# A change to a kernel

A Trainium2 kernel in raw Bass. Each change is traced through the code before it is run; then its result is given, and at the end why.

## The inputs

From the reference program:

~~~python
kernel_name = 'mk_decoder_preln_d2_seqx_r4_e06c68'
~~~

The reference program's inputs, by name, type and shape:

~~~text
x: float32 [16, 128, 256]
ctx_1024: float32 [16, 128, 256]
L0_attn_w_q: float32 [256, 1024]
L0_attn_w_k: float32 [256, 1024]
L0_attn_w_v: float32 [256, 1024]
L0_attn_w_u: float32 [1024, 256]
L0_attn_b_u: float32 [256]
L0_xattn_in_proj_w: float32 [768, 256]
L0_xattn_in_proj_b: float32 [768]
L0_xattn_out_proj_w: float32 [256, 256]
L0_xattn_out_proj_b: float32 [256]
L0_ffn_gamma: float32 [256]
L0_ffn_beta: float32 [256]
L0_ffn_w_q: float32 [2048, 256]
L0_ffn_keys: float32 [8, 64, 2, 128]
L0_ffn_key_in: float32 [4096, 256]
L0_ffn_key_out: float32 [4096, 256]
L1_attn_Wq: float32 [256, 256]
L1_attn_bq: float32 [256]
L1_attn_Wk: float32 [256, 256]
L1_attn_bk: float32 [256]
L1_attn_Wv: float32 [256, 256]
L1_attn_bv: float32 [256]
L1_attn_Wo: float32 [256, 256]
L1_attn_bo: float32 [256]
L1_attn_g: float32 [16]
L1_attn_Wg1: float32 [128, 256]
L1_attn_bg1: float32 [128]
L1_attn_Wg2: float32 [16, 128]
L1_attn_bg2: float32 [16]
L1_xattn_W: float32 [256, 256]
L1_xattn_b: float32 [256]
L1_ffn_gate_w: float32 [16, 256]
L1_ffn_expert_bias: float32 [16]
L1_ffn_w_gate: float32 [16, 256, 256]
L1_ffn_w_up: float32 [16, 256, 256]
L1_ffn_w_down: float32 [16, 256, 256]
L1_ffn_shared_gate_w: float32 [256, 256]
L1_ffn_shared_up_w: float32 [256, 256]
L1_ffn_shared_down_w: float32 [256, 256]
~~~

## The kernel

This version passes the check below. Parts that the changes do not touch are left out, as marked.

~~~python
from contextlib import ExitStack
import concourse.bass as bass
from concourse import mybir
P = 128
D = 256
KD = D // P
NB = 16
PAIRS = NB // 2
NH = 16
UNITS = 8
LN_EPS = 1e-5
NEG = -1.0e30
# ... lines 13 to 22 left out
        self.sem, self.per = sem, per
# ... lines 24 to 26 left out
    def __init__(self, sem, per=None, ahead=0):
        self.sem, self.per, self.ahead, self.i, self.k = sem, per, ahead, 0, 0
# ... lines 29 to 36 left out
class Scope:
    def __init__(self, nc, ctx, tag):
        self.nc, self.ctx, self.tag, self.sems, self.counted = nc, ctx, tag, [], []
    def sb(self, name, shape, dt=F32):
        return self.ctx.enter_context(self.nc.sbuf_tensor(f"{self.tag}_{name}", shape, dt))
    def ps(self, name, shape, dt=F32):
        return self.ctx.enter_context(self.nc.psum_tensor(f"{self.tag}_{name}", shape, dt))
    def sem(self, name):
        sem = self.ctx.enter_context(self.nc.semaphore(f"{self.tag}_{name}"))
        self.sems.append(sem)
        return sem
# ... lines 48 to 51 left out
        for sem in self.sems:
# ... lines 53 to 59 left out
class LayerNorm:
# ... lines 61 to 77 left out
    def statistics(self, dve, n):
# ... lines 79 to 82 left out
        for b in range(2):
            last = dve.bn_stats(self.stats[:, b, :], self.x[:, bass.ds(2 * n + b, 1), :].rearrange("p a d -> p (a d)"))
# ... lines 85 to 97 left out
    def apply(self, dve, n):
# ... lines 99 to 101 left out
        for b in range(2):
            last = dve.tensor_scalar(self.xn[:, b, :], self.x[:, bass.ds(2 * n + b, 1), :].rearrange("p a d -> p (a d)"),
                                     self.mv[:, b, 0:1], self.rstd[:, b:b + 1], ALU.subtract, ALU.mult)
        last.then_inc(self.xn_ready, 1)
    def transposed(self, pe, bank, ident, n, one=None):
# ... lines 107 to 112 left out
class HeadAttention:
    def __init__(self, s, head_dim, ident, mask, attnT, gated=False, vector_copies=()):
        self.ident, self.mask, self.attnT, self.vector_copies = ident, mask, attnT, vector_copies
# ... lines 116 to 121 left out
        self.score_bank = [s.ps(f"score{n}", [P, 512]) for n in range(2)]
        self.probT_bank = [s.ps(f"probT_bank{n}", [P, 512]) for n in range(2)]
        self.out_bank = s.ps("out_bank", [P, 512])
# ... lines 125 to 139 left out
    def pe_scores(self, pe, i, u, par, scores, first=False):
# ... lines 141 to 170 left out
        before = self.probT_ready[u % 2]
# ... lines 172 to 175 left out
    def copy_probT(self, eng, i, u, copy):
        eng.wait_ge(self.transposed.sem, self.transposed.at(i, u + 1))
        eng.wait_ge(self.weighted.sem, self.weighted.at(i, max(u - 1, 0)))
        copy(self.probT[:, u % 2, :], self.probT_bank[u % 2][:, :]).then_inc(self.probT_ready[u % 2].sem, 1)
# ... lines 180 to 194 left out
    def copy_out(self, copy, eng, i, c):
        eng.wait_ge(self.weighted.sem, self.weighted.at(i, (c + 1) * self.chunk_units))
        dst = self.attnT(c)
        copy(dst, self.out_bank[:, 0:dst.shape[1]]).then_inc(self.out_ready.sem, 1)
# ... lines 199 to 213 left out
    def add_bias(self, pool, i, x, bias, ln):
        pool.wait_ge(ln.xn_ready, i + 1)
        pair = x[:, bass.ds(2 * i, 2), :]
# ... lines 217 to 225 left out
    def dve_residual(self, dve, i, x):
        dve.wait_ge(self.projected, i + 1)
        dve.wait_ge(self.bias_added.sem, self.bias_added.at(i, 1))
        pair = x[:, bass.ds(2 * i, 2), :]
# ... lines 230 to 234 left out
    def on_act(self, act, i, before, after):
        for u in range(UNITS):
# ... lines 237 to 241 left out
            if u not in self.vector_copies:
                self.copy_probT(act, i, u, act.copy)
# ... lines 244 to 248 left out
    def on_dve(self, dve, i, par, before, after, gate=None):
# ... lines 250 to 268 left out
def stage_causal_attention(nc, x, ident, ones_row, ident_bf, mask_bf, half_mask, x_in, w_q, w_k, w_v, w_u, b_u):
    HD = 64
    HW = NH * HD
# ... lines 272 to 275 left out
    with ExitStack() as ctx:
        s = Scope(nc, ctx, "a0")
        w_nat = s.sb("w_nat", [P, 3, KD, HW])
        w = [s.sb(f"w_{part}", [P, 3, KD, HW], F32R) for part in ("high", "low")]
        wu = s.sb("wu", [P, MT, D])
        bu = s.sb("bu", [P, D])
        xnT = [s.sb(f"xnT_{part}", [P, KD, 2 * P], F32R) for part in ("high", "low")]
# ... lines 283 to 299 left out
        def _(sp):
            x_tiles = x_in.rearrange("b t d -> t b d")
            sp.dma_start(x[:, 0:4, :], x_tiles[:, 0:4, :]).then_inc(x_loaded, 16)
            for m, src in enumerate((w_q, w_k, w_v)):
                sp.dma_start(w_nat[:, m, :, :], src.rearrange("(k p) n -> p k n", p=P)).then_inc(loaded, 16)
# ... lines 305 to 318 left out
        def _(pe):
            def produce(n, r):
# ... lines 321 to 325 left out
                elif r < 10:
                    which = 0 if r < 6 else 1
                    for m in range(2):
                        t = 2 * ((r - 2) % 4) + m
                        for k in range(KD):
                            last = split_product(pe, bank[:, m * 256:(m + 1) * 256],
                                                 [part[:, which, k, t * P:(t + 1) * P] for part in w],
                                                 [part[:, k, :] for part in xnT], k == 0, k == KD - 1)
                else:
                    b, half = (r - 10) // 2, (r - 10) % 2
                    for k in range(KD):
                        last = split_product(pe, bank[:, :], [part[:, k, b * P:(b + 1) * P] for part in xnT],
# ... lines 338 to 380 left out
        def empty(eng, n, r, par, scaled_copy):
# ... lines 382 to 384 left out
            if r < 2:
                high = scaled_copy(xnT[0][:, :, r * P:(r + 1) * P], bank[:, 0:2 * P].rearrange("p (k t) -> p k t", k=KD), 1.0)
                if r == 0:
                    high.then_inc(xn_high.sem, 1)
                    return
                xn_links.begin(n)
                xn_links.link(eng, high)
# ... lines 392 to 404 left out
        def low_part(dve, r):
            return dve.tensor_tensor(xnT[1][:, :, r * P:(r + 1) * P],
                                     ring.bank[r][:, 0:2 * P].rearrange("p (k t) -> p k t", k=KD),
                                     xnT[0][:, :, r * P:(r + 1) * P], ALU.subtract)
# ... lines 409 to 413 left out
        def _(act):
# ... lines 415 to 418 left out
            for m in range(3):
                act.copy(w[0][:, m, :, :], w_nat[:, m, :, :]).then_inc(high_ready, 1)
# ... lines 421 to 432 left out
        def _(dve):
# ... lines 434 to 440 left out
            for r in range(1, SLOTS, 2):
# ... lines 442 to 444 left out
                if r == 1:
                    ln.apply(dve, 1)
                    for m in range(3):
                        dve.wait_ge(high_ready, m + 1)
                        dve.tensor_tensor(w[1][:, m, :, :], w_nat[:, m, :, :], w[0][:, m, :, :], ALU.subtract) \
# ... lines 450 to 478 left out
class Ring:
    def __init__(self, s, slots):
        self.bank = [s.ps(f"ring{n}", [P, 512]) for n in range(2)]
# ... lines 482 to 495 left out
def pairs_by_two(eng):
    with eng.Fori(0, PAIRS // 2 - 1) as h:
        for par in range(2):
            yield 2 * h + par, par
    for par in range(2):
        yield PAIRS - 2 + par, par
def pairs_but_last(eng):
    with eng.Fori(0, PAIRS - 1) as i:
# ... lines 504 to 510 left out
class Turner:
    def __init__(self, s, banks, ident, name="w"):
        self.banks, self.ident, self.jobs = banks, ident, []
# ... lines 514 to 516 left out
    def weight(self, w, wT, tiles):
        for k in range(KD):
            for t in range(0, tiles, 4):
                m = min(4, tiles - t)
                self.jobs.append(([w[:, t + j, k * P:(k + 1) * P] for j in range(m)], wT[:, k, t * P:(t + m) * P]))
    def on_pe(self, pe):
        for n, (blocks, _) in enumerate(self.jobs):
            pe.wait_ge(self.copied[n % 2], n // 2)
            at = 0
            for b in blocks:
# ... lines 527 to 530 left out
    def _copy(self, eng, copy, parity):
        for n, (blocks, dst) in enumerate(self.jobs):
            if n % 2 == parity:
                eng.wait_ge(self.turned[parity], n // 2 + 1)
                cols = sum(b.shape[0] for b in blocks)
                copy(dst, self.banks[parity][:, 0:cols]).then_inc(self.copied[parity], 1)
    def on_act(self, act):
        self._copy(act, act.copy, 0)
    def on_dve(self, dve):
        self._copy(dve, dve.tensor_copy, 1)
    def split_on_act(self, act):
        for n, (_, (high, _)) in enumerate(self.jobs):
            act.wait_ge(self.turned[n % 2], n // 2 + 1)
            act.copy(high, self.banks[n % 2][:, :]).then_inc(self.high_copied, 1)
    def split_on_dve(self, dve):
        for n, (_, (high, low)) in enumerate(self.jobs):
            dve.wait_ge(self.high_copied, n + 1)
            dve.tensor_tensor(low, self.banks[n % 2][:, :], high, ALU.subtract).then_inc(self.copied[n % 2], 1)
# ... lines 549 to 560 left out
        last = pe.matmul(dst, rows(k), w(k), start=(k == 0), stop=(k == KD - 1))
    return last
class TurnRing:
    def __init__(self, s, order, turns_before):
        self.order, self.turns_before = order, turns_before
        self.slot = {name: (bank, lead) for name, bank, lead in order}
        self.bank = [s.ps(f"ring{n}", [P, 512]) for n in range(2)]
        self.produced = [s.counting(f"produced{n}", 0) for n in range(2)]
        self.emptied = [s.counting(f"emptied{n}", 0) for n in range(2)]
    def _earlier(self, turn, name):
        bank, count = self.slot[name][0], 0
        for t in range(-self.turns_before, turn + 1):
            for other, at, lead in self.order:
                if t == turn and other == name:
# ... lines 575 to 600 left out
def stage_chunked_attention(nc, x, ident, head_mask, ctx_in, w_in, b_in, w_out, b_out):
# ... lines 602 to 606 left out
    with ExitStack() as ctx:
        s = Scope(nc, ctx, "x0")
        w_nat = s.sb("w_nat", [P, 8, D])
        w_couples = s.sb("w_couples", [P, 2, D])
        wT = s.sb("wT", [P, KD, 8 * P])
# ... lines 612 to 618 left out
        xnT = s.sb("xnT", [P, KD, 2 * P])
# ... lines 620 to 628 left out
        score = s.ps("score", [P, 2, 512])
        turned_bank = [s.ps(f"turned{n}", [P, 512]) for n in range(2)]
        out = [s.ps(f"out{n}", [P, 512]) for n in range(2)]
# ... lines 632 to 634 left out
        turner.weight(w_nat[:, 0:6, :], wT, 6)
        for block in range(KD):
            turner.jobs.append(([w_couples[:, t, block * P:(block + 1) * P] for t in range(2)], wT[:, block, NO:NO + D]))
# ... lines 638 to 661 left out
        def _(sp):
            pair = ctx_in.rearrange("b t d -> t b d")
            sp.dma_start(w_nat[:, 0:6, :], w_in.rearrange("(t p) n -> p t n", p=P)).then_inc(loaded, 16)
            sp.dma_start(w_nat[:, 6:8, :], w_out.rearrange("(t p) n -> p t n", p=P)).then_inc(loaded, 16)
# ... lines 666 to 674 left out
            with sp.Fori(0, PAIRS - 1) as n:
                ring.wait_filled(sp, n, "ctx", -2)
                sp.dma_start(ctx_sb[:, :, :], pair[:, bass.ds(2 * n + 2, 2), :]).then_inc(ctx_loaded, 16)
            sp.wait_ge(ctx_loaded, 16 * PAIRS)
        @block.gpsimd
        def _(pool):
# ... lines 681 to 689 left out
            for t in range(2):
                pool.tensor_copy(w_couples[:, t, :].rearrange("p (n a d) -> p n a d", n=COUPLES, a=2),
                                 w_nat[:, 6 + t, :].rearrange("p (a n d) -> p n a d", a=2, n=COUPLES)).then_inc(coupled, 1)
            ln.root(pool, 1)
            for i, _ in pairs_by_two(pool):
                pool.wait_ge(ln.xn_ready, i + 1)
                pair = x[:, bass.ds(2 * i, 2), :]
# ... lines 697 to 700 left out
        def _(pe):
            def produce(i, name):
# ... lines 703 to 714 left out
                elif name == "values":
                    for c in range(4):
                        for k in range(KD):
                            for a in range(2):
                                last = pe.matmul(bank[CHUNK * a:CHUNK * (a + 1), c * P:(c + 1) * P],
                                                 ctxT[:, k, c * CHUNK:(c + 1) * CHUNK],
                                                 wT[:, k, NV + a * P:NV + (a + 1) * P], start=(k == 0),
                                                 stop=(k == KD - 1), skip_group_check=True)
                else:
                    w0, act = (NK, ctxT) if name == "keys" else (NQ, xnT)
                    for m in range(KD):
                        for k in range(KD):
                            last = pe.matmul(bank[:, m * 256:(m + 1) * 256], wT[:, k, w0 + m * P:w0 + (m + 1) * P],
# ... lines 728 to 747 left out
            def turn(i, b):
# ... lines 749 to 767 left out
            def project(i, b):
                pe.wait_ge(normed.sem, normed.at(i, b + 1))
                for k in range(KD):
                    last = pe.matmul(out[b][:, 0:D], attnT[:, b, k, :], wT[:, k, NO:NO + D], start=(k == 0),
# ... lines 772 to 791 left out
            for i, _ in pairs_by_two(pe):
                scores(i, 1, 0)
                turn(i, 0)
# ... lines 795 to 802 left out
                turn(i, 1)
# ... lines 804 to 816 left out
        def _(act):
            def empty(i, name):
# ... lines 819 to 822 left out
                if name in ("xn", "ctx"):
                    dst = xnT if name == "xn" else ctxT
                    last = act.copy(dst[:, :, :].rearrange("p k t -> p (k t)"), bank[:, :])
# ... lines 826 to 840 left out
            def copy_turned(i, b):
                for bank in range(2):
                    act.wait_ge(turned.sem, turned.at(i, 2 * b + bank + 1))
                    act.copy(probT[:, 4 * bank:4 * bank + 4, :].rearrange("p c q -> p (c q)"), turned_bank[bank][:, :]) \
# ... lines 845 to 865 left out
        def _(dve):
            def shift(i, b):
# ... lines 868 to 873 left out
                dve.tensor_tensor(prob[:, :, :], by_head, top[:, :].unsqueeze(2).broadcast_to([P, NH, CHUNK]),
                                  ALU.subtract).then_inc(shifted.sem, 1)
# ... lines 876 to 882 left out
            def add_residual(i, b):
                dve.wait_ge(projected.sem, projected.at(i, b + 1))
                dve.wait_ge(bias_added, i + 1)
                tile = x[:, bass.ds(2 * i + b, 1), :].rearrange("p a d -> p (a d)")
# ... lines 887 to 923 left out
def stage_gated_attention(nc, x, ident, head_mask, w_q, b_q, w_k, b_k, w_v, b_v, w_o, b_o, g_in, w_g1, b_g1, w_g2, b_g2,
# ... lines 925 to 930 left out
    with ExitStack() as ctx:
        s = Scope(nc, ctx, "a1")
        w_nat = s.sb("w_nat", [P, 9, D])
        wT = s.sb("wT", [P, KD, 9 * P])
# ... lines 935 to 941 left out
        xnT = [s.sb(f"xnT{n}", [P, KD, 2 * P]) for n in range(2)]
# ... lines 943 to 961 left out
        score = [s.ps(f"score{n}", [P, 2, 512]) for n in range(2)]
        out = [s.ps(f"out{n}", [P, 512]) for n in range(2)]
# ... lines 964 to 967 left out
        turner.weight(w_nat, wT, 9)
        turner.jobs.append(([wg2[:, :]], wg2T[:, :]))
        w_loaded = s.sem("w_loaded")
# ... lines 971 to 995 left out
        def _(sp):
            for n, w in enumerate((w_q, w_k, w_v, w_o)):
                sp.dma_start(w_nat[:, 2 * n:2 * n + 2, :], w.rearrange("(t p) n -> p t n", p=P)).then_inc(w_loaded, 16)
            sp.dma_start(w_nat[:, 8, :], w_g1).then_inc(w_loaded, 16)
            sp.dma_start(wg2[:, :], w_g2).then_inc(w_loaded, 16)
# ... lines 1001 to 1011 left out
        def _(pool):
# ... lines 1013 to 1025 left out
            def add_bias(n):
                pool.wait_ge(ln.xn_ready, n + 1)
                pair = x[:, bass.ds(2 * n, 2), :]
# ... lines 1029 to 1041 left out
        def _(pe):
            def produce(i, name, par):
# ... lines 1044 to 1049 left out
                elif name in ("qk0", "qk1"):
                    b = int(name[2])
                    last = token_major(pe, bank[:, :], lambda k: xnT[par][:, k, b * P:(b + 1) * P],
                                       lambda k: wT[:, k, NQ:NQ + 2 * D])
                elif name == "hidden":
                    for k in range(KD):
                        last = pe.matmul(bank[:, 0:2 * P], wT[:, k, NG:NG + GH], xnT[par][:, k, :],
# ... lines 1057 to 1063 left out
                elif name == "values":
                    for b in range(2):
                        last = token_major(pe, bank[:, b * D:(b + 1) * D],
                                           lambda k: xnT[par][:, k, b * P:(b + 1) * P],
                                           lambda k: wT[:, k, NV:NV + D])
# ... lines 1069 to 1099 left out
            def project(i, b):
                pe.wait_ge(normed.sem, normed.at(i, b + 1))
                for t in range(KD):
                    last = pe.matmul(out[b][:, 0:D], attnT[:, b, t, :], wT[:, t, NO:NO + D], start=(t == 0),
# ... lines 1104 to 1106 left out
            pe.wait_ge(w_loaded, N_WEIGHTS * 16)
# ... lines 1108 to 1144 left out
        def _(act):
            def empty(i, name, n, par):
# ... lines 1147 to 1149 left out
                if name == "xn":
                    last = act.copy(xnT[par][:, :, :].rearrange("p k t -> p (k t)"), bank[:, :])
# ... lines 1152 to 1191 left out
        def _(dve):
# ... lines 1193 to 1238 left out
            def add_residual(i, b):
                dve.wait_ge(projected.sem, projected.at(i, b + 1))
                dve.wait_ge(bias_added, i + 1)
                tile = x[:, bass.ds(2 * i + b, 1), :].rearrange("p a d -> p (a d)")
# ... lines 1243 to 1287 left out
class LateInputs:
    NE = 16
    HID = 256
    def __init__(self, s, ctx_in, w_in, b_in, gate_w, gate_b, s_gate, s_up, s_down):
        self.ctx_in, self.w_in, self.b_in, self.gate_w, self.gate_b = ctx_in, w_in, b_in, gate_w, gate_b
        self.shared = (s_gate, s_up, s_down)
        self.w_nat = s.sb("aligned_w", [P, 2, D])
# ... lines 1295 to 1297 left out
        self.gw = s.sb("gw", [self.NE, D])
        self.gb_row = s.sb("gb_row", [1, self.NE])
        self.gate_bias = s.sb("gate_bias", [P, self.NE])
        self.experts_w = s.sb("experts_w", [P, 6, D])
        self.xnT = [s.sb(f"xnT_{part}", [P, KD, NB * P], F32R) for part in ("high", "low")]
        self.wT = [s.sb(f"wT0_{part}", [P, 3, KD, self.HID], F32R) for part in ("high", "low")]
# ... lines 1304 to 1308 left out
    def take_bank(self, s):
        self.route_bank = s.ps("route", [P, NB, 2, self.NE])
    def load(self, sp):
        pairs = self.ctx_in.rearrange("b t d -> t b d")
        sp.dma_start(self.w_nat[:, :, :], self.w_in.rearrange("(t p) n -> p t n", p=P)).then_inc(self.loaded, 16)
# ... lines 1314 to 1319 left out
        for m, w in enumerate(self.shared):
            sp.dma_start(self.experts_w[:, 2 * m:2 * m + 2, :], w.rearrange("(t p) n -> p t n", p=P)) \
                .then_inc(self.shared_loaded, 16)
def stage_aligned_attention(nc, x, ident, ones_row, late):
    SLOTS = 3
    NE = late.NE
    with ExitStack() as ctx:
        s = Scope(nc, ctx, "x1")
        w_nat, bias, ctx_next, ctx_all = late.w_nat, late.bias, late.ctx_next, late.ctx_all
# ... lines 1329 to 1331 left out
        xnT = s.sb("xnT", [P, KD, 2 * P])
# ... lines 1333 to 1336 left out
        gate_parts = s.sb("gate_parts", [P, KD, 2, NE], F32R)
# ... lines 1338 to 1341 left out
        score_bank = s.ps("score", [P, 512])
        turn_bank = s.ps("turn", [P, 512])
        out_bank = s.ps("out", [P, 2 * D])
        next_bank = s.ps("next", [P, 512])
        loaded, ctx_loaded = late.loaded, late.ctx_loaded
# ... lines 1347 to 1367 left out
        shared_banks = (turn_bank, out_bank, score_bank)
        block = s.block()
        @block.sync
        def _(sp):
            ctx_pairs = late.ctx_in.rearrange("b t d -> t b d")
            with sp.Fori(1, PAIRS) as n:
                ring.arrived(sp, n - 1, 1)
                sp.dma_start(ctx_next[:, :, :], ctx_pairs[:, bass.ds(2 * n, 2), :]).then_inc(ctx_loaded, 16)
# ... lines 1376 to 1387 left out
        def _(pe):
            def produce(n, r, par):
# ... lines 1390 to 1400 left out
                else:
                    ring.wait_slot(pe, n, 0)
                    for m in range(KD):
                        for k in range(KD):
                            last = pe.matmul(bank[:, m * 256:(m + 1) * 256], fused[:, k, m * P:(m + 1) * P],
                                             xnT[:, k, :], start=(k == 0), stop=(k == KD - 1))
# ... lines 1407 to 1429 left out
            def logits(n):
# ... lines 1431 to 1433 left out
                high, low = late.xnT
                for b in range(2):
                    tokens = slice((2 * n + b) * P, (2 * n + b + 1) * P)
                    dst = late.route_bank[:, 2 * n + b, :, :]
                    for k in range(KD):
                        pe.matmul(dst.rearrange("p a e -> p (a e)"), high[:, k, tokens],
                                  gate_parts[:, k, :, :].rearrange("p a e -> p (a e)"), start=(k == 0), stop=False,
                                  skip_group_check=True)
                        pe.matmul(dst[:, 1, :], low[:, k, tokens], gate_parts[:, k, 0, :],
                                  start=False, stop=(k == KD - 1), skip_group_check=True)
            pe.wait_ge(loaded, 32)
            for m in range(KD):
                for t in range(2):
                    pe.matmul(turn_bank[:, m * D:(m + 1) * D], w_nat[:, t, m * P:(m + 1) * P], w_nat[:, t, :],
                              start=(t == 0), stop=(t == 1))
            for m in range(KD):
                for t in range(2):
                    last = pe.matmul(out_bank[:, m:m + 1], w_nat[:, t, m * P:(m + 1) * P], bias[:, t:t + 1],
                                     start=(t == 0), stop=(t == 1))
            last.then_inc(fused_made, 1)
            pe.wait_ge(late.gate_loaded, 32)
            for k in range(KD):
                pe.transpose(next_bank[:, k * NE:(k + 1) * NE], late.gw[:, k * P:(k + 1) * P], ident[0:NE, 0:NE])
            pe.matmul(next_bank[:, KD * NE:(KD + 1) * NE], ones_row[:, :], late.gb_row[:, :], start=True, stop=True) \
# ... lines 1458 to 1465 left out
            pe.wait_ge(late.values_loaded, 16)
            pe.wait_ge(gate_ready, 1)
            for i, par in pairs_written_out():
# ... lines 1469 to 1472 left out
                for b in range(2):
                    last = pe.transpose(turn_bank[:, b * P:(b + 1) * P], prob[:, b, :], ident[:, :])
# ... lines 1475 to 1487 left out
            pe.wait_ge(late.shared_loaded, 48)
            for m, bank in enumerate(shared_banks):
                if bank is out_bank:
                    pe.wait_ge(added.sem, added.at(PAIRS, 0))
                for k in range(KD):
                    for t in range(2):
                        last = pe.transpose(bank[:, k * D + t * P:k * D + (t + 1) * P],
                                            late.experts_w[:, 2 * m + t, k * P:(k + 1) * P], ident[:, :])
# ... lines 1496 to 1500 left out
        def _(act):
            def empty(n, r, par):
# ... lines 1503 to 1505 left out
                if r < 2:
                    dst = xnT if r == 0 else ctxT[par]
                    last = act.copy(dst[:, :, :].rearrange("p k t -> p (k t)"), bank[:, :])
# ... lines 1509 to 1513 left out
            def round_next(n):
# ... lines 1515 to 1517 left out
                act.copy(late.xnT[0][:, :, n * 2 * P:(n + 1) * 2 * P], next_bank[:, :].rearrange("p (k t) -> p k t", k=KD)) \
# ... lines 1519 to 1529 left out
            act.copy(fused[:, :, :].rearrange("p k d -> p (k d)"), turn_bank[:, :]).then_inc(fused_ready, 1)
# ... lines 1531 to 1536 left out
            for i, par in pairs_written_out():
# ... lines 1538 to 1546 left out
                act.copy(probT[:, :, :].rearrange("p b t -> p (b t)"), turn_bank[:, 0:2 * P]).then_inc(probT_ready.sem, 1)
# ... lines 1548 to 1553 left out
            for m, bank in enumerate(shared_banks):
                act.wait_ge(shared_turned, m + 1)
                act.copy(late.wT[0][:, m, :, :].rearrange("p k n -> p (k n)"), bank[:, :]).then_inc(shared_high, 1)
            round_next(PAIRS - 1)
        @block.vector
        def _(dve):
# ... lines 1560 to 1571 left out
            def remainder_next(n):
# ... lines 1573 to 1575 left out
                high, low = (part[:, :, n * 2 * P:(n + 1) * 2 * P] for part in late.xnT)
                dve.tensor_tensor(low, next_bank[:, :].rearrange("p (k t) -> p k t", k=KD), high, ALU.subtract) \
# ... lines 1578 to 1584 left out
            gate_turned_bank = next_bank[:, 0:KD * NE].rearrange("p (k e) -> p k e", k=KD)
            dve.tensor_copy(late.gate_bias[:, :], next_bank[:, KD * NE:(KD + 1) * NE])
            dve.tensor_copy(gate_parts[:, :, 0, :], gate_turned_bank).then_inc(gate_copied, 1)
            dve.wait_ge(gate_copied, 1)
            dve.tensor_tensor(gate_parts[:, :, 1, :], gate_turned_bank, gate_parts[:, :, 0, :], ALU.subtract) \
# ... lines 1590 to 1614 left out
            for m, bank in enumerate(shared_banks):
                dve.wait_ge(shared_high, m + 1)
                high, low = (w[:, m, :, :].rearrange("p k n -> p (k n)") for w in late.wT)
                dve.tensor_tensor(low, bank[:, :], high, ALU.subtract).then_inc(shared_low, 1)
            remainder_next(PAIRS - 1)
def stage_product_keys(nc, x, ident, gamma, beta, w_q, keys, key_in, key_out):
# ... lines 1621 to 1624 left out
    PICKS = H * TOP
# ... lines 1626 to 1630 left out
    with ExitStack() as ctx:
        s = Scope(nc, ctx, "f")
        hT = s.sb("hT", [P, KD, TOKENS])
        kiT = [s.sb(f"kiT_{part}", [P, KD, SPLIT, P], F32R) for part in ("high", "low")]
# ... lines 1635 to 1640 left out
        with ExitStack() as prep_ctx:
# ... lines 1642 to 1650 left out
            banks = [p.ps(f"bank{n}", [P, 512]) for n in range(2)]
            pair_bank = p.ps("pair", [P, 512])
            key_turner, rest_turner = Turner(p, banks, ident, "k"), Turner(p, banks, ident, "r")
            turner = Turner(p, banks, ident)
            for k in range(KD):
                for r in range(0, R, 4):
                    blocks = [gel[:, r + j, k * P:(k + 1) * P] for j in range(4)]
                    if r < SPLIT:
                        turner.jobs.append((blocks, [part[:, k, r:r + 4, :].rearrange("p r c -> p (r c)") for part in kiT]))
                    else:
                        rest_turner.jobs.append((blocks, kiT_rest[:, k, r - SPLIT:r - SPLIT + 4, :]
# ... lines 1662 to 1690 left out
            def _(pool):
# ... lines 1692 to 1694 left out
                with pool.Fori(0, PAIRS) as i:
# ... lines 1696 to 1700 left out
            def _(pe):
                with pe.Fori(0, PAIRS) as i:
# ... lines 1703 to 1722 left out
            def copy_fused(eng, copy, par):
                for n in range(par, 4, 2):
                    eng.wait_ge(fused_ready[par], n // 2 + 1)
                    copy(fused[:, n // 2, par * H * NK:(par + 1) * H * NK], banks[par][:, :]) \
                        .then_inc(fused_copied[par], 1)
            @block.scalar
            def _(act):
                with act.Fori(0, PAIRS) as i:
                    act.wait_ge(pair_turned, i + 1)
                    act.copy(hT[:, :, bass.ds(i * 2 * P, 2 * P)],
                             pair_bank[:, :].rearrange("p (k t) -> p k t", k=KD)).then_inc(pair_copied, 1)
                key_turner.on_act(act)
                copy_fused(act, act.copy, 0)
# ... lines 1736 to 1738 left out
            def _(dve):
                ln.statistics(dve, 0)
                ln.apply(dve, 0)
                with dve.Fori(0, PAIRS) as i:
# ... lines 1743 to 1760 left out
                dve.tensor_tensor(bn_shift[:, :], beta_col[:, :], bn_shift[:, :], ALU.subtract)
# ... lines 1762 to 1764 left out
        hT_pair = [s.sb(f"hT_pair_{part}", [P, KD, 2 * P], F32R) for part in ("high", "low")]
# ... lines 1766 to 1776 left out
        high = s.sb("high", [P, 2, PICKS], U32)
# ... lines 1778 to 1785 left out
        sim_bank = [s.ps(f"sim{n}", [P, 512]) for n in range(2)]
        act_bank = [s.ps(f"act{n}", [P, 512]) for n in range(2)]
        g_bank = [s.ps(f"g{n}", [P, 512]) for n in range(2)]
        out_bank = s.ps("out", [P, 2, D])
        turn_bank = s.ps("turn", [P, 512])
# ... lines 1791 to 1817 left out
        def batch_norm(act, n):
            if not exists(n):
                return
            for k in range(KD):
                last = act.activation(xbT[:, k, :], hT[:, k, bass.ds(n * 2 * P, 2 * P)], ACT.Identity,
                                      bias=bn_shift[:, k:k + 1], scale=bn_scale[:, k:k + 1])
            last.then_inc(xb_ready, 1)
            act.copy(hT_pair[0][:, :, :], hT[:, :, bass.ds(n * 2 * P, 2 * P)]).then_inc(h_high, 1)
        @block.tensor
        def _(pe):
# ... lines 1828 to 1839 left out
            def turn_codes(i, t):
# ... lines 1841 to 1845 left out
                for m in range(3):
                    last = pe.transpose(turn_bank[:, m * P:(m + 1) * P],
# ... lines 1848 to 1852 left out
            for i in pairs_but_last(pe):
                def activations(u):
                    q = u % 2
                    pe.wait_ge(act_used[q].sem, act_used[q].at(i, u // 2))
                    for j in range(2):
                        for k in range(KD):
# ... lines 1859 to 1862 left out
                            else:
                                last = pe.matmul(dst, kiT_rest[:, k, r - SPLIT, :], hT[:, k, bass.ds(i * 2 * P, 2 * P)],
# ... lines 1865 to 1926 left out
        def _(dve):
            def choose(chain, i, t):
# ... lines 1929 to 1950 left out
                dve.tensor_tensor(weight[:, :, :], pick[:, :, :], pick[:, :, 0:1].broadcast_to([P, H, TOP]),
                                  ALU.subtract).then_inc(weight_in, 1)
# ... lines 1953 to 1970 left out
                dve.tensor_scalar(high[:, 0, :], index[:, 1, :], 1, 6, ALU.bitwise_and, ALU.logical_shift_left)
                chain.link(dve, dve.tensor_single_scalar(high[:, 1, :], index[:, 1, :], 1, ALU.logical_shift_right))
                dve.wait_ge(codes_turned.sem, codes_turned.at(n, 0))
                for d in range(2):
                    dve.tensor_tensor(codes[:, 0, d, :], high[:, 0, :], index[:, 0, :], ALU.add)
                    dve.tensor_copy(codes[:, 1, d, :], high[:, 1, :])
# ... lines 1977 to 1984 left out
            def one_hot(chain, i, t):
# ... lines 1986 to 1990 left out
                turned = turn_bank[:, 0:3 * P].rearrange("p (m a t) -> p m a t", m=3, a=2)
# ... lines 1992 to 1998 left out
                for q, rows in enumerate(halves):
                    last = dve.tensor_tensor(w_twice[rows, 1, :, :],
                                             turned[rows, 2, q, :].unsqueeze(2).broadcast_to([HALF, HALF, 2]),
                                             w_twice[rows, 0, :, :], ALU.subtract)
# ... lines 2003 to 2031 left out
            def residual(i, t):
                dve.wait_ge(out_ready.sem, out_ready.at(i, t + 1))
                xb = x[:, bass.ds(2 * i + t, 1), :].rearrange("p a d -> p (a d)")
# ... lines 2035 to 2039 left out
            def split_pair(i):
                if exists(i):
                    dve.wait_ge(h_high, i + 1)
                    dve.tensor_tensor(hT_pair[1][:, :, :], hT[:, :, bass.ds(i * 2 * P, 2 * P)], hT_pair[0][:, :, :],
                                      ALU.subtract).then_inc(h_low, 1)
# ... lines 2045 to 2055 left out
                choose(links, i + 1, 0)
                residual(i, 1)
                if exists(i + 1):
                    links.end()
def stage_experts(nc, x, ident, late, w_gate, w_up, w_down, out, stored):
    NE = 16
    TOP = 8
    ROUTE_SCALE = 2.826
    HID = 256
    TOKENS = NB * P
# ... lines 2066 to 2074 stand in the diff
        left = s.sb("left", [P, NB, NE])
        total = s.sb("total", [P, NB])
        combine = s.sb("combine", [P, NB, NE + 1])
        wT = [late.wT, [s.sb(f"wT1_{part}", [P, 3, KD, HID], F32R) for part in ("high", "low")]]
        silu = s.sb("silu", [P, 2, GROUP])
        act_up = s.sb("act_up", [P, 2, GROUP])
        hidden = [s.sb(f"hidden_{part}", [P, 2, 2, GROUP], F32R) for part in ("high", "low")]
# ... lines 2082 to 2092 stand in the diff
        gate_ready = [s.counting(f"gate_ready{n}", GROUPS) for n in range(2)]
        up_ready = [s.counting(f"up_ready{n}", GROUPS) for n in range(2)]
        silu_ready = [s.counting(f"silu_ready{n}", GROUPS) for n in range(2)]
        product_ready = [s.counting(f"product_ready{n}", GROUPS) for n in range(2)]
        high_ready = [s.counting(f"high_ready{n}", GROUPS) for n in range(2)]
        low_ready = [s.counting(f"low_ready{n}", GROUPS) for n in range(2)]
        y_ready = [s.counting(f"y_ready{n}", GROUPS) for n in range(2)]
        y_added = [s.counting(f"y_added{n}", GROUPS) for n in range(2)]
        route_links = Chain(s.sem("route_links"))
        block = s.block()
        def wait(eng, signal, i, k):
            eng.wait_ge(signal.sem, signal.at(i, k))
        @block.sync
# ... lines 2106 to 2118 stand in the diff
                    wait(sp, y_added[n], NE, g + 1)
                sp.dma_start(tiles[:, 4 * g:4 * g + 4, :], x[:, 4 * g:4 * g + 4, :]).then_inc(stored, 16)
            sp.wait_ge(stored, 16 * GROUPS)
        @block.gpsimd
        def _(pool):
            pool.memset(combine[:, :, 0:1], 1.0).then_inc(ones_set, 1)
        def all_experts(eng, on_engine):
            on_engine(0, 0)
            with eng.Fori(0, NE // 2 - 1) as h:
                on_engine(2 * h + 1, 1)
# ... lines 2129 to 2142 stand in the diff
                for k in range(KD):
                    last = split_product(pe, bank[:, :], [w[:, which, k, m * P:(m + 1) * P] for w in wT[par]],
                                         [part[:, k, g * GROUP:(g + 1) * GROUP] for part in xnT], k == 0, k == KD - 1)
                return last
            def hidden_unit(g, m):
                wait(pe, silu_ready[m], e, g)
                projection(gate_bank[m], 0, g, m).then_inc(gate_ready[m].sem, 1)
                wait(pe, product_ready[m], e, g)
                projection(up_bank[m], 1, g, m).then_inc(up_ready[m].sem, 1)
            def down(g):
                for m in range(2):
                    wait(pe, low_ready[m], e, g + 1)
                for n in range(2):
                    wait(pe, y_added[n], e, g)
                    for t in range(2):
                        for k in range(2):
                            at = (2 * n + t) * P
                            last = split_product(pe, y_bank[n][:, t * D:(t + 1) * D],
                                                 [part[:, g % 2, k, at:at + P] for part in hidden],
                                                 [w[:, 2, k, :] for w in wT[par]], k == 0, k == 1)
                    last.then_inc(y_ready[n].sem, 1)
            for g in range(GROUPS):
                hidden_unit(g, 0)
# ... lines 2166 to 2173 stand in the diff
            all_experts(pe, lambda e, par, last_one=False: expert_on_pe(pe, e, par, last_one))
        @block.scalar
# ... lines 2176 to 2182 stand in the diff
                def round_product(g, m):
                    wait(act, product_ready[m], e, g + 1)
                    if g < 2:
                        wait(act, y_ready[1], e, 0)
                    else:
                        wait(act, y_ready[1], e, g - 1)
                    act.copy(hidden[0][:, g % 2, m, :], act_up[:, m, :]).then_inc(high_ready[m].sem, 1)
                for g in range(GROUPS):
                    for m in range(2):
                        wait(act, gate_ready[m], e, g + 1)
                        wait(act, product_ready[m], e, g)
                        act.activation(silu[:, m, :], gate_bank[m][:, :], ACT.Silu).then_inc(silu_ready[m].sem, 1)
                        if m == 1:
                            round_product(g, 0)
                        elif g >= 1:
                            round_product(g - 1, 1)
                    if g < 3 and not last_one:
                        if g == 0:
                            wait(act, y_ready[1], e, 0)
                        copy_weights(e + 1, 1 - par, g)
                round_product(GROUPS - 1, 1)
            all_experts(act, expert_on_act)
        @block.vector
# ... lines 2206 to 2213 stand in the diff
            def route(step):
                def link(ins):
                    route_links.link(dve, ins)
                if step == 0:
                    dve.wait_ge(logits_exp, 1)
                    link(dve.tensor_scalar(score[:, :, :], score[:, :, :], 1.0, None, ALU.add))
                    link(dve.reciprocal(score[:, :, :], score[:, :, :]))
                    link(dve.tensor_tensor(chosen_by[:, :, :], score[:, :, :],
                                           gate_bias[:, :].unsqueeze(1).broadcast_to([P, NB, NE]), ALU.add))
                elif step == 1:
# ... lines 2224 to 2230 left out
                else:
# ... lines 2232 to 2236 left out
                    link(dve.tensor_tensor(combine[:, :, 1:NE + 1], score[:, :, :],
                                           total[:, :].unsqueeze(2).broadcast_to([P, NB, NE]), ALU.mult))
            def expert_on_dve(e, par, last_one=False):
                def add(g):
                    for n in range(2):
                        wait(dve, y_ready[n], e, g + 1)
                        for t in range(2):
                            tile = 4 * g + 2 * n + t
                            weight = combine[:, tile, bass.ds(e, 1)] if not isinstance(e, int) else combine[:, tile, e:e + 1]
                            last = dve.scalar_tensor_tensor(x[:, tile, :], y_bank[n][:, t * D:(t + 1) * D], weight,
                                                            x[:, tile, :], ALU.mult, ALU.add)
                        last.then_inc(y_added[n].sem, 1)
                def remainder(g, m):
                    wait(dve, high_ready[m], e, g + 1)
# ... lines 2251 to 2256 stand in the diff
                        wait(dve, low_ready[m], e, g)
                        dve.tensor_tensor(act_up[:, m, :], silu[:, m, :], up_bank[m][:, :], ALU.mult) \
                            .then_inc(product_ready[m].sem, 1)
                        if m == 1:
                            remainder(g, 0)
                        elif g >= 1:
                            remainder(g - 1, 1)
                    if g == GROUPS - 1:
                        remainder(g, 1)
                    if g >= 1:
                        add(g - 1)
                    if g < 3 and not last_one:
# ... lines 2269 to 2298 left out
def decoder(nc, out, a):
    with ExitStack() as ctx:
        s = Scope(nc, ctx, "g")
        x = s.sb("x", [P, NB + 2, D])
        ident = s.sb("ident", [P, P])
# ... lines 2304 to 2318 left out
        late = LateInputs(s, a["ctx_1024"], a["L1_xattn_W"], a["L1_xattn_b"], a["L1_ffn_gate_w"],
                          a["L1_ffn_expert_bias"], a["L1_ffn_shared_gate_w"], a["L1_ffn_shared_up_w"],
                          a["L1_ffn_shared_down_w"])
        stage_gated_attention(nc, x, ident, head_mask, a["L1_attn_Wq"], a["L1_attn_bq"],
                              a["L1_attn_Wk"], a["L1_attn_bk"], a["L1_attn_Wv"], a["L1_attn_bv"],
                              a["L1_attn_Wo"], a["L1_attn_bo"], a["L1_attn_g"], a["L1_attn_Wg1"],
                              a["L1_attn_bg1"], a["L1_attn_Wg2"], a["L1_attn_bg2"], late.load)
        late.take_bank(s)
        stage_aligned_attention(nc, x, ident, ones_row, late)
        stage_experts(nc, x, ident, late, a["L1_ffn_w_gate"], a["L1_ffn_w_up"], a["L1_ffn_w_down"], out, stored)
# ... lines 2329 to 2350 left out
~~~

## The check

Each version is built for the chip and then run in the instruction-level simulator with its race detector on. The run must end, and the outputs must be finite and agree with the reference within bounds. A version can fail by a data race, a semaphore race, a deadlock, NaN or inf, wrong values, a read of memory that it has not written, or a refusal by the build. The simulator fills memory that was never written with NaN and refuses most reads of bytes that still belong to an earlier tile.

## Change 1, to the kernel above

~~~diff
--- before.py
+++ after.py
@@ -2066,9 +2066,13 @@
     GROUP = 512
     GROUPS = TOKENS // GROUP
     TAKEN = -3.0e38
+    BLOCK = 32
+    LOADED = 16 * 3 * KD * (P // BLOCK)
     with ExitStack() as ctx:
         s = Scope(nc, ctx, "m")
-        gate_bias, xnT, route_bank, w_nat = late.gate_bias, late.xnT, late.route_bank, late.experts_w
+        gate_bias, xnT, route_bank = late.gate_bias, late.xnT, late.route_bank
+        w_blocks = [s.sb(f"w_blocks{n}", [P, 3, KD, HID]) for n in range(2)]
+        w_turn = s.sb("w_turn", [P, 3, KD, HID])
         score = s.sb("score", [P, NB, NE])
         chosen_by = s.sb("chosen_by", [P, NB, NE])
         top = s.sb("top", [P, NB, TOP])
@@ -2082,11 +2086,10 @@
         gate_bank = [s.ps(f"gate{n}", [P, GROUP]) for n in range(2)]
         up_bank = [s.ps(f"up{n}", [P, GROUP]) for n in range(2)]
         y_bank = [s.ps(f"y{n}", [P, 2 * D]) for n in range(2)]
-        turn_bank = s.ps("turn", [P, 512])
         ones_set = s.sem("ones_set")
         logits_ready = s.sem("logits_ready")
         logits_exp = s.sem("logits_exp")
-        w_loaded = s.sem("w_loaded")
+        w_loaded = [s.sem(f"w_loaded{n}") for n in range(2)]
         w_turned = s.counting("w_turned", 3)
         w_high = s.counting("w_high", 3)
         w_low = s.counting("w_low", 3)
@@ -2106,13 +2109,22 @@
         def _(sp):
             for done in (w_turned, w_high, w_low):
                 sp.sem_inc(done.sem, 3)
-            with sp.Fori(1, NE + 1) as e:
-                wait(sp, w_turned, e, 0)
+            def load_blocks(e, n):
                 for m, w in enumerate((w_gate, w_up, w_down)):
-                    sp.dma_start(w_nat[:, 2 * m:2 * m + 2, :],
-                                 w[bass.ds(e - 1, 1), :, :].rearrange("a o n -> (a o) n").rearrange("(t p) n -> p t n", p=P)) \
-                        .then_inc(w_loaded, 16)
-            sp.wait_ge(w_loaded, 48 * NE)
+                    blocks = w[bass.ds(e - 1, 1), :, :].rearrange("e (a i) (k b j) -> (e i) b k a j", i=BLOCK, k=KD, j=BLOCK)
+                    for b in range(P // BLOCK):
+                        for k in range(KD):
+                            sp.dma_start(w_blocks[n][BLOCK * b:BLOCK * (b + 1), m, k, :].rearrange("i (a j) -> i a j", j=BLOCK),
+                                         blocks[:, b, k, :, :]).then_inc(w_loaded[n], 16)
+            load_blocks(1, 1)
+            load_blocks(2, 0)
+            with sp.Fori(1, NE // 2) as h:
+                for n in (1, 0):
+                    e = 2 * h + 2 - n
+                    wait(sp, w_turned, e - 2, 3)
+                    load_blocks(e, n)
+            for n in range(2):
+                sp.wait_ge(w_loaded[n], LOADED * NE // 2)
             tiles = out.rearrange("b t d -> t b d")
             for g in range(GROUPS):
                 for n in range(2):
@@ -2129,14 +2141,6 @@
                 on_engine(2 * h + 2, 0)
             on_engine(NE - 1, 1)
             on_engine(NE, 0, last_one=True)
-        def turn_weights(pe, e, m):
-            pe.wait_ge(w_loaded, 48 * e)
-            wait(pe, w_low, e, m)
-            for k in range(KD):
-                for t in range(2):
-                    last = pe.transpose(turn_bank[:, k * HID + t * P:k * HID + (t + 1) * P],
-                                        w_nat[:, 2 * m + t, k * P:(k + 1) * P], ident[:, :])
-            last.then_inc(w_turned.sem, 1)
         def expert_on_pe(pe, e, par, last_one=False):
             wait(pe, w_low, e, 3)
             def projection(bank, which, g, m):
@@ -2166,8 +2170,6 @@
                 hidden_unit(g, 1)
                 if g >= 1:
                     down(g - 1)
-                if g < 3 and not last_one:
-                    turn_weights(pe, e + 1, g)
             down(GROUPS - 1)
         @block.tensor
         def _(pe):
@@ -2176,7 +2178,7 @@
         def _(act):
             def copy_weights(e, par, m):
                 wait(act, w_turned, e, m + 1)
-                act.copy(wT[par][0][:, m, :, :].rearrange("p k n -> p (k n)"), turn_bank[:, :]).then_inc(w_high.sem, 1)
+                act.copy(wT[par][0][:, m, :, :], w_turn[:, m, :, :]).then_inc(w_high.sem, 1)
             act.wait_ge(logits_ready, 1)
             act.activation(score[:, :, :], score[:, :, :], ACT.Exp, scale=-1.0).then_inc(logits_exp, 1)
             def expert_on_act(e, par, last_one=False):
@@ -2206,8 +2208,13 @@
         def _(dve):
             def copy_weights(e, par, m):
                 wait(dve, w_high, e, m + 1)
-                high, low = (w[:, m, :, :].rearrange("p k n -> p (k n)") for w in wT[par])
-                dve.tensor_tensor(low, turn_bank[:, :], high, ALU.subtract).then_inc(w_low.sem, 1)
+                high, low = (w[:, m, :, :] for w in wT[par])
+                dve.tensor_tensor(low, w_turn[:, m, :, :], high, ALU.subtract).then_inc(w_low.sem, 1)
+            def turn_blocks(e, par, m):
+                if m == 0:
+                    dve.wait_ge(w_loaded[par], (LOADED // 2) * (e + par))
+                dve.transpose(w_turn[:, m, :, :].rearrange("p k n -> p (k n)"),
+                              w_blocks[par][:, m, :, :].rearrange("p k n -> p (k n)")).then_inc(w_turned.sem, 1)
             route_links.link(dve, dve.tensor_copy(score[:, :, :], route_bank[:, :, 0, :]))
             dve.tensor_tensor(score[:, :, :], score[:, :, :], route_bank[:, :, 1, :], ALU.add).then_inc(logits_ready, 1)
             dve.wait_ge(ones_set, 1)
@@ -2251,6 +2258,8 @@
                     dve.tensor_tensor(hidden[1][:, g % 2, m, :], act_up[:, m, :], hidden[0][:, g % 2, m, :],
                                       ALU.subtract).then_inc(low_ready[m].sem, 1)
                 for g in range(GROUPS):
+                    if g < 3 and not last_one:
+                        turn_blocks(e + 1, 1 - par, g)
                     for m in range(2):
                         wait(dve, silu_ready[m], e, g + 1)
                         wait(dve, up_ready[m], e, g + 1)
~~~

### Trace

1. The hunks, in order.
 - Constants `BLOCK = 32` and `LOADED = 16 * 3 * KD * (P // BLOCK)`. The stage drops its `w_nat` name and gains `w_blocks[0..1]` and `w_turn`, each [128, 3, 2, 256] fp32.
 - PSUM `turn_bank` goes, and `w_loaded` becomes two semaphores.
 - SP: `load_blocks`, two preloads, a loop over h, and final waits.
 - PE: `turn_weights` and its call go.
 - ACT: `copy_weights` reads `w_turn[:, m]`.
 - DVE: `copy_weights` reads `w_turn[:, m]`; new `turn_blocks` increments `w_turned`.
 - DVE expert loop: `turn_blocks(e + 1, 1 - par, g)` opens each g < 3.

2. Space. The additions are 2·6144 + 6144 = 18432 B per partition. The printed large residents are x 18432, `late.xnT` 32768, two `wT` pairs 24576, `hidden` 16384, `silu` and `act_up` 8192, and `experts_w` 6144. With the additions that is about 125 KB, and the smaller tensors and a possible 16 KB `ctx_all` leave it well under the roughly 208 KiB that the Trainium skill (SBUF) gives as usable. PSUM shrinks by one bank.

3. Does the layout come out right? The old result was wT[p, k, n] = w[n, 128k+p]. The load pattern `"e (a i) (k b j) -> (e i) b k a j"` with i = j = 32 and k = 2 infers a = 8 and b = 4, and stores `w_blocks[32b+i, m, k, 32a+j]` = w[32a+i, 128k+32b+j]. The Trainium skill (VectorE) states that the engine's transpose handles independent 32×32 blocks. Thus `w_turn[32b+j, k, 32a+i]` = w[32a+i, 128k+32b+j]. For p = 37, k = 1, n = 70: b = 1, j = 5, a = 2, i = 6, giving w[70, 165], and 128+37 = 165. The needed value.

4. Shapes and operands. Source `blocks[:, b, k, :, :]` is [32, 8, 32]; destination `[BLOCK*b:BLOCK*(b+1), m, k, :]` split as `i (a j)` is also [32, 8, 32]. Dim 0 alone carries partitions. `(e i)` merges a size-1 dimension into a strided one; e has one index, so the merge is exact arithmetically, though how the builder treats it is not printed. The transpose operands are [128, 512] fp32 in SBUF, both dimensions multiples of 32. ACT and DVE still write the F32R `wT` tiles themselves, and both DVE inputs start at partition 0.

5. Load counts. One expert issues 3·4·2 = 24 DMAs, or 384 increments, equal to `LOADED`. The DVE wait is `(LOADED // 2) * (e + par)`. For e = 1, par = 1: 384. For e = 2, par = 0: 384. For e = 3: 768. For e = 16: 3072. The buffers match: odd e uses n = 1 and even e uses n = 0. The SP loop has h = 1..7 and covers e = 3..16, so each semaphore ends at 384·8 = 3072, as the final wait asks.

6. Can a partial load satisfy a wait? The Trainium skill (DMA) warns that two DMAs sharing a semaphore can fill each other's counts. Here every wait asks for the total of all DMAs issued so far on that semaphore. The next 24 are held by `wait(sp, w_turned, e - 2, 3)`, which follows the DVE's wait. No foreign increments are available, so the full total is the only way through.

7. Does SP overwrite blocks still being read? The body of `at` is left out; the initial `sem_inc(done.sem, 3)` together with PE's expert-0 wait `(w_low, 0, 3)` fits 3e + k, up to a constant offset. For e = 3 SP waits for the initial count plus the three completed transposes of expert 1. For e = 16 it waits for all transposes through expert 14. The last read precedes the reload.

8. Two engines now add to `w_turned`: SP at the start, DVE three times per expert. For expert 1, m = 0, ACT waits for the initial count plus the DVE's first increment. The DVE's first increment needs `w_loaded[1]` at 384, and those DMAs are issued by SP after its three `sem_inc` lines. So the initial 3 is always there first. `w_high` and `w_low` increments come later in that same chain, so PE's expert-0 wait on `w_low` is met by SP's increments.

9. The removed `wait(pe, w_low, e, m)` guarded one shared bank. Is `w_turn[:, m]` guarded? Expert 0: the DVE transposes into slot 0, ACT waits for that and copies, the DVE's `copy_weights` waits `w_high` and reads, incrementing `w_low`. Slot 0 is rewritten at the start of expert 1. ACT's read is finished because that earlier DVE wait on `w_high` covered it.

10. The DVE's own read of slot 0 before the rewrite: between them, `remainder(1, 0)` is issued after the g = 0 copy, and g = 2 waits `low_ready[0]` for it. The Trainium skill (PSUM) calls the VectorE queue strict FIFO, so that completion covers the earlier read. Slot 1 is read at the end of g = 1; the g = 3 waits need `remainder(2, ·)`, issued afterwards. Slot 2 is read at the end of g = 2; the next expert's g = 0 waits need `remainder(3, ·)`. Each slot is therefore separated by an explicit wait.

11. Does losing PE's part expose `wT[1 - par]`? PE last read it in expert e-1. ACT at g = 0 runs `wait(act, y_ready[1], e, 0)` before copying, which asks for every down group of e-1. The DVE's low write waits for `w_high` after that. PE starts expert e+1 on `wait(pe, w_low, e, 3)` for its own e. The order survives.

12. Deadlock. At g the DVE first waits for loads only, never for ACT or PE. SP's load of e waits for transposes done during DVE expert e-3, while the DVE needs that load in expert e-1. The chain always points backwards. The last expert neither turns nor copies, and expert 15 turns 16, already requested at h = 7.

13. Weighing. The riskiest new access is the reuse of `w_turn` without the old `w_low` wait, closed by the `w_high` wait in the DVE's `copy_weights` and by the later `low_ready` waits. The remaining doubt is the builder's acceptance of `(e i)` and of the fp32 transpose. No fault follows from the printed lines, so the forecast is that it passes.

Verdict before the run: it passes the check (chance of passing: 82 in 100).

### Result

The version passed the check.

## Why change 1 passed

A near version failed with a semaphore race:

~~~text
SemaphoreRace: DVE (I-10901) waits for semaphore $143 m_w_loaded >= 384, which can be met by SP (I-9195) (incremented it to 16), SP (I-9196) (incremented it to 32), SP (I-9197) (incremented it to 48), SP (I-9198) (incremented it to 64), SP (I-9199) (incremented it to 80), SP (I-9200) (incremented it to 96), SP (I-9201) (incremented it to 112), SP (I-9202) (incremented it to 128), SP (I-9203) (incremented it to 144), SP (I-9204) (incremented it to 160), SP (I-9205) (incremented it to 176), SP (I-9206) (incremented it to 192), SP (I-9207) (incremented it to 208), SP (I-9208) (incremented it to 224), SP (I-9209) (incremented it to 240), SP (I-9210) (incremented it to 256), SP (I-9211) (incremen [cut]
~~~

From that version to this one:

~~~diff
--- before.py
+++ after.py
@@ -2090,5 +2090,5 @@
         logits_ready = s.sem("logits_ready")
         logits_exp = s.sem("logits_exp")
-        w_loaded = s.sem("w_loaded")
+        w_loaded = [s.sem(f"w_loaded{n}") for n in range(2)]
         w_turned = s.counting("w_turned", 3)
         w_high = s.counting("w_high", 3)
@@ -2116,5 +2116,5 @@
                         for k in range(KD):
                             sp.dma_start(w_blocks[n][BLOCK * b:BLOCK * (b + 1), m, k, :].rearrange("i (a j) -> i a j", j=BLOCK),
-                                         blocks[:, b, k, :, :]).then_inc(w_loaded, 16)
+                                         blocks[:, b, k, :, :]).then_inc(w_loaded[n], 16)
             load_blocks(1, 1)
             load_blocks(2, 0)
@@ -2124,5 +2124,6 @@
                     wait(sp, w_turned, e - 2, 3)
                     load_blocks(e, n)
-            sp.wait_ge(w_loaded, LOADED * NE)
+            for n in range(2):
+                sp.wait_ge(w_loaded[n], LOADED * NE // 2)
             tiles = out.rearrange("b t d -> t b d")
             for g in range(GROUPS):
@@ -2212,5 +2213,5 @@
             def turn_blocks(e, par, m):
                 if m == 0:
-                    dve.wait_ge(w_loaded, LOADED * e)
+                    dve.wait_ge(w_loaded[par], (LOADED // 2) * (e + par))
                 dve.transpose(w_turn[:, m, :, :].rearrange("p k n -> p (k n)"),
                               w_blocks[par][:, m, :, :].rearrange("p k n -> p (k n)")).then_inc(w_turned.sem, 1)
~~~

The riskiest place is the load semaphore. SP preloads expert 1 into `w_blocks[1]` and expert 2 into `w_blocks[0]` back to back, 24 DMAs each, with nothing waiting between. The near version counted both on one `w_loaded`, so up to 768 could arrive while the DVE waited for 384 (`LOADED * e`, e = 1). Increments from expert 2's blocks could fill in for missing ones of expert 1. The message says this: DVE (I-10901) "waits for semaphore $143 m_w_loaded >= 384, which can be met by SP (I-9195)" and further SP DMAs. The list is cut, so that it runs on into expert 2's DMAs is likely rather than shown.

The deciding rule is in the message and in the Trainium skill's DMA page: two DMAs in flight on one semaphore can fill each other's count when a wait asks for less than their total; the page advises one semaphore per in-flight slot. Here `.then_inc(w_loaded[n], 16)` separates the buffers, and `dve.wait_ge(w_loaded[par], (LOADED // 2) * (e + par))` asks 384, 384, 768, up to 3072. On each semaphore that is everything issued so far, because `wait(sp, w_turned, e - 2, 3)` holds back the next load into that buffer until its three transposes are done. By the skill page, the near version could read stale blocks on a chip; not run.

The trace in hindsight. The forecast was right. Step 6 decided it: each wait asks for the total issued on its semaphore, and the next 24 DMAs are held by the `w_turned` wait. Step 5's 384, 768 and 3072 recount correctly. Step 13 ranked `w_turn` reuse as riskiest; the near run points to the load count, which step 6 had closed. Steps 9 and 10 rested on the left-out DVE call of `copy_weights`, step 7 on the left-out body of `at`, and step 2 on a guessed size for `ctx_all`. The pass settles, for the build and simulator, the `(e i)` merge and the fp32 block transpose.

To carry over. When a change prefetches into two buffers with many DMAs, check that every increment a wait does not count is ordered after that wait or after the increments it counts; a semaphore shared by both buffers fails this when their loads are in flight together and a wait asks for less than their total, one per buffer holds if reloads wait for the consumer.
